# A change to a kernel

A Trainium2 kernel in raw Bass. Each change is traced through the code before it is run; then its result is given, and at the end why.

## The inputs

The reference program's inputs, by name, type and shape:

~~~text
L0_attn_hidden_states: float32 [8, 512, 128]
L0_attn_Wq: float32 [128, 128]
L0_attn_bq: float32 [128]
L0_attn_Wk: float32 [128, 128]
L0_attn_bk: float32 [128]
L0_attn_Wv: float32 [128, 128]
L0_attn_bv: float32 [128]
L0_attn_Wo: float32 [384, 128]
L0_attn_bo: float32 [128]
L0_attn_Wg: float32 [128, 3]
L0_attn_bg: float32 [3]
L0_attn_Wc: float32 [512, 128]
L0_attn_bc: float32 [128]
L0_attn_Ws: float32 [128, 1]
L0_attn_bs: float32 [1]
L0_ffn_Wq: float32 [1024, 128]
L0_ffn_keys: float32 [8, 32, 2, 64]
L0_ffn_W_down: float32 [8192, 128]
L0_ffn_W_up: float32 [8192, 128]
~~~

## The kernel

This version passes the check below. Parts that the changes do not touch are left out, as marked.

~~~python
from contextlib import ExitStack
import concourse.bass as bass
from concourse import mybir
from concourse.alu_op_type import AluOpType as ALU
F32 = mybir.dt.float32
BF16 = mybir.dt.bfloat16
ACT = mybir.ActivationFunctionType
AX_X = mybir.AxisListType.X
P = 128
RATIO = 4
SELECT_K = 64
WINDOW = 32
STEP_W = WINDOW // 2
N_HEADS = 16
COMP, SEL, WIN = range(3)
HEADS = 8
KEYS = 32
DKEY = 64
TOPK = 16
VECS = 2 * HEADS
SLOTS = 22
PAIRS = [(5, 0), (6, 0), (7, 0), (0, 7), (0, 6), (0, 5), (0, 4), (0, 3), (0, 2), (0, 1), (2, 0),
# ... lines 23 to 26 left out
CANDS = len(PAIRS)
THIRDS = CANDS - 1 - 2 * SLOTS
TWO = 2 * CANDS
def before(pair):
    return {(i, j) for i in range(pair[0] + 1) for j in range(pair[1] + 1)}
# ... lines 32 to 38 left out
    runs = []
# ... lines 40 to 49 left out
OUT_SCALE = 256 * 1e5
TAKEN = -1e30
NO_SCORE = -3.3e38
HALF_V = VECS // 2
HALF_H = HEADS // 2
def program(nc, x, wq, bq, wk, bk, wv, bv, wo, bo, wg, bg, wc, bc, ws, bs,
            ffn_wq, ffn_keys, ffn_down, ffn_up, out):
    B, L, D = x.shape
    assert D == P and L % P == 0 and B % 2 == 0
    TB = L // P
    TILES = B * TB
    BLOCKS = L // RATIO
    WPT = P // WINDOW
    WKEYS = STEP_W * (WPT - 1) + WINDOW
    WTOK = STEP_W * WPT * (TB - 1) + WKEYS
    CS = BLOCKS + SELECT_K
    SCALE = float((D // N_HEADS) ** -0.5)
    HK = HEADS * KEYS
    assert TB == 4 and BLOCKS == P and TB * WKEYS + CS <= 512 and 2 * HK <= 512
    ctx = ExitStack()
    with ctx:
        def sb(name, shape, dt=F32):
            return ctx.enter_context(nc.sbuf_tensor(name, shape, dt))
        def bank(name):
            return ctx.enter_context(nc.psum_tensor(name, [P, 512], F32))
        def sem(name):
            return ctx.enter_context(nc.semaphore(name))
# ... lines 77 to 86 left out
        ones_row = sb("ones_row", [1, TB * P])
        rank_row = sb("rank_row", [P, SELECT_K])
        neg_half = sb("neg_half", [P, TILES])
        win_mask = sb("win_mask", [P, TB, WKEYS], BF16)
# ... lines 91 to 116 left out
        mv1 = sb("mv1", [P, TILES, 2])
        var1, rstd1, prod1, nmr1 = (sb(n, [P, TILES]) for n in ("var1", "rstd1", "prod1", "nmr1"))
        geluT = sb("geluT", [TWO, TILES * P])
        z_sb = sb("z_sb", [4 * B, L])
        gexp = sb("gexp", [P, 3, TB, B])
        gsig = sb("gsig", [P, 3, TILES])
        gexp1 = sb("gexp1", [P, 3, TILES])
        gpair, gall, gsum, gnorm = (sb(n, [P, TILES]) for n in ("gpair", "gall", "gsum", "gnorm"))
        gates = sb("gates", [P, 3, TB, B])
        sel_a = sb("sel_a", [B, L])
        sel_b = sb("sel_b", [B, L])
        sel_m = sb("sel_m", [B, 8])
        sel_mask = sb("sel_mask", [B, L])
        sel_cnt = sb("sel_cnt", [B, L])
        sel_rank = sb("sel_rank", [B, L])
        zero_row = sb("zero_row", [B, L])
        rankT = sb("rankT", [P, TB, B])
        pick = sb("pick", [P, TB, SELECT_K])
        qw = sb("qw", [P, L])
        kw, vw = (sb(n, [P, WTOK]) for n in ("kw", "vw"))
        xsel = sb("xsel", [SELECT_K, D])
        csT = sb("csT", [P, CS])
        qcs, kcs, vcs = (sb(n, [P, CS]) for n in ("qcs", "kcs", "vcs"))
        vww = sb("vww", [WKEYS + 1, TB, D])
        vwc = sb("vwc", [P, 2, D])
        nmax = sb("nmax", [P, 6])
        rsum = sb("rsum", [P, 6])
        rinv = sb("rinv", [P, 6])
        rgate = sb("rgate", [P, 6])
        p_win = sb("p_win", [P, TB, WKEYS])
        p_cs = sb("p_cs", [P, CS])
        pT_win = sb("pT_win", [WKEYS + 1, TB, P])
        pT_cs = sb("pT_cs", [P, 2, P])
        spare = sb("spare", [P, 2, TB, D])
        sum2, nmean2, sq2, var2, rstd2, nmr2 = (
            sb(n, [P, TB]) for n in ("sum2", "nmean2", "sq2", "var2", "rstd2", "nmr2"))
        s_norm = [sb(f"s_norm{i}", [P, TB, D]) for i in range(2)]
# ... lines 154 to 178 left out
        y_sb = sb("y_sb", [P, TB, D])
        x_in = [sem(f"x_in{i}") for i in range(4)]
        keys_in, fwq_in, zw_in, down_in, w_late = (
            sem(n) for n in ("keys_in", "fwq_in", "zw_in", "down_in", "w_late"))
        FWQ_DMAS, ZW_DMAS, DOWN_DMAS, LATE_DMAS = 2, 2 + 4, 2, 9 + TB + 1
        bqs_done = sem("bqs_done")
        consts = sem("consts")
        keysT_ready, keysT_out, fold_ready, sim_w_done, expert_of_done, experts_ready, experts_in = (
            sem(n) for n in ("keysT_ready", "keysT_out", "fold_ready", "sim_w_done", "expert_of_done", "experts_ready",
                             "experts_in"))
        gaps_step, gaps_of_done = sem("gaps_step"), sem("gaps_of_done")
        stats1, mean1, norm1_ready, xn_done = (
            sem("stats1"), sem("mean1"), sem("norm1_ready"), [sem("xn_done_even"), sem("xn_done_odd")])
        pool_step = sem("pool_step")
        xt_full, xt_out, side_full, side_out = (sem(n) for n in ("xt_full", "xt_out", "side_full", "side_out"))
        zw_done, z_ready, z_done, gate_ready = (sem(n) for n in ("zw_done", "z_ready", "z_done", "gate_ready"))
        unit_full, unit_out = sem("unit_full"), sem("unit_out")
        sim_ready, sim_top8, sim_used, top_done = sem("sim_ready"), sem("sim_top8"), sem("sim_used"), sem("top_done")
        topT_ready, topT_out, gap_ready, gap_out = (sem(n) for n in ("topT_ready", "topT_out", "gap_ready", "gap_out"))
        slot_gap_done, last8_done, past_done, side_done = (
            sem(n) for n in ("slot_gap_done", "last8_done", "past_done", "side_done"))
        key_done, slot_key_done, key8_done, over_done = (
            sem(n) for n in ("key_done", "slot_key_done", "key8_done", "over_done"))
        out_by_done, drop_done, den_done, rden_done = (
            sem(n) for n in ("out_by_done", "drop_done", "den_done", "rden_done"))
        wgt_done, c_ready, c_out = (sem(n) for n in ("wgt_done", "c_ready", "c_out"))
        act_done, f_ready, tanh_done, f_out = sem("act_done"), sem("f_ready"), sem("tanh_done"), sem("f_out")
        sel_step, rank_out, rankT_ready, rankT_out, pick_done = (
            sem(n) for n in ("sel_step", "rank_out", "rankT_ready", "rankT_out", "pick_done"))
        gate_exp, gate_step, gate_sig, gate_inv = (sem(n) for n in ("gate_exp", "gate_step", "gate_sig", "gate_inv"))
        s_ready, max_done, p_exp, rinv_done, rgate_done, p_scaled = (
            sem(n) for n in ("s_ready", "max_done", "p_exp", "rinv_done", "rgate_done", "p_scaled"))
        out_ready, sums2, mean2, squares2, norm2_step, norm2_ready, s_done = (
            sem(n) for n in ("out_ready", "sums2", "mean2", "squares2", "norm2_step", "norm2_ready", "s_done"))
        y_step, y_free, y_done, y_stored = sem("y_step"), sem("y_free"), sem("y_done"), sem("y_stored")
        X_PARTS = [(0, 1), (1, 2), (2, 4), (4, B)]
        NORM_GROUPS = [(0, 1), (1, 2), (2, 4), (4, 6), (6, B)]
        POOL_NORMS = [1, 2, 4]
        ACT_NORMS = [3, 5, 6, 7]
        assert sorted([0] + POOL_NORMS + ACT_NORMS) == list(range(B))
        M_UNITS = 12
        (U_QW, U_KW, U_VW, U_COMP, U_SEL, U_SELT, U_QK, U_V,
         U_VWW, U_VWC, U_PTW, U_PTC) = range(M_UNITS)
        def m_unit(b, k):
            return M_UNITS * b + k
        x_v = x.rearrange("b (t p) d -> p (b t) d", p=P)
        out_v = out.rearrange("b (t p) d -> p (b t) d", p=P)
        CONSTS = 5 + WPT
        TURNS = TILES + 2 * TB
        tiles = range(TILES)
        rows = range(B)
        block = ctx.enter_context(nc.Block())
        @block.sync
        def _(sp):
# ... lines 233 to 236 left out
            for k, src in enumerate([bs[0:1], bg[0:1], bg[1:2], bg[2:3]]):
                sp.dma_start(bz_sb[k * B:(k + 1) * B, :],
                             src.rearrange("(a n) -> a n", a=1).to_broadcast([B, 1])).then_inc(zw_in, 16)
            for dst, src in ((down_sb, ffn_down), (wup_sb, ffn_up)):
                sp.dma_start(dst[:, :, :], src[0:2 * P, :].rearrange("(k p) d -> p k d", p=P)).then_inc(down_in, 16)
# ... lines 242 to 247 left out
            for j in range(TB):
                sp.dma_start(vww[WKEYS:WKEYS + 1, j, :], bo.rearrange("(a n) -> a n", a=1)).then_inc(w_late, 16)
            sp.wait_ge(consts, CONSTS)
            sp.dma_start(pT_win[WKEYS:WKEYS + 1, :, :], ones_row[:, :].rearrange("a (t p) -> a t p", t=TB)
                         ).then_inc(w_late, 16)
            def store_y(b):
                sp.wait_ge(y_done, b + 1)
                sp.dma_start(out_v[:, bass.ts(b, TB), :], y_sb[:, :, :]).then_inc(y_stored, 16)
# ... lines 256 to 262 left out
        def _(pool):
            steps = [0]
            def step(ins):
                steps[0] += 1
                ins.then_inc(consts, 1)
                pool.wait_ge(consts, steps[0])
            nc.gpsimd.memset(zw_rows[:, :, :, :], 0.0)
            step(nc.gpsimd.memset(keysT[:, :, :, :], 0.0))
# ... lines 271 to 283 left out
            for k in range(2):
                nc.gpsimd.iota(part_id[:, k, :], pattern=[[0, P]], base=k * P, channel_multiplier=1,
                               allow_small_or_imprecise_dtypes=True)
            step(nc.gpsimd.iota(rank_row[:, :], pattern=[[1, SELECT_K]], base=1, channel_multiplier=0,
                                allow_small_or_imprecise_dtypes=True))
            for g, (b0, b1) in enumerate(NORM_GROUPS):
                pool.wait_ge(mean1, b1)
                t = slice(TB * b0, TB * b1)
                nc.gpsimd.tensor_scalar(var1[:, t], mv1[:, t, 1], 1e-5, None, ALU.add).then_inc(pool_step, 1)
                pool.wait_ge(pool_step, 3 * g + 1)
                nc.gpsimd.tensor_tensor(rstd1[:, t], var1[:, t], neg_half[:, t], ALU.pow).then_inc(pool_step, 1)
                pool.wait_ge(pool_step, 3 * g + 2)
                nc.gpsimd.tensor_tensor(prod1[:, t], mv1[:, t, 0], rstd1[:, t], ALU.mult).then_inc(pool_step, 1)
                pool.wait_ge(pool_step, 3 * g + 3)
                nc.gpsimd.tensor_scalar(nmr1[:, t], prod1[:, t], -1.0, None, ALU.mult).then_inc(norm1_ready, 1)
                pool.wait_ge(norm1_ready, g + 1)
                for b in range(b0, b1):
                    if b in POOL_NORMS:
                        for t in range(TB * b, TB * b + TB):
                            last = nc.gpsimd.tensor_scalar(xn_all[:, t, :], x_sb[:, t, :], rstd1[:, t:t + 1],
                                                           nmr1[:, t:t + 1], ALU.mult, ALU.add)
                        last.then_inc(xn_done[b % 2], 1)
            def past_of(n):
                pool.wait_ge(last8_done, n + 1)
                if n >= 1:
                    pool.wait_ge(side_done, n)
                nc.gpsimd.tensor_tensor(past[:, :, :], gap[n % 4][:, :, :],
                                        last8[n % 2][:, :, 7:8].to_broadcast([P, HEADS, CANDS]),
                                        ALU.subtract).then_inc(past_done, 1)
            def keys_of(n):
                pool.wait_ge(side_done, n + 1)
                pool.wait_ge(experts_in, 1)
                if n >= 2:
                    pool.wait_ge(slot_key_done, 2 * n - 2)
                nc.gpsimd.tensor_tensor(key[n % 2][:, :, :], side[:, :, :], order[:, :, :],
                                        ALU.add).then_inc(key_done, 1)
            def over_of(n):
                pool.wait_ge(key8_done, n + 1)
                if n >= 1:
                    pool.wait_ge(out_by_done, n)
                nc.gpsimd.tensor_tensor(over[:, :, :], key[n % 2][:, :, :],
                                        key8[:, :, 7:8].to_broadcast([P, HEADS, CANDS]),
                                        ALU.subtract).then_inc(over_done, 1)
            def drop_of(n):
                pool.wait_ge(out_by_done, n + 1)
                if n >= 1:
                    pool.wait_ge(den_done, n)
                nc.gpsimd.tensor_tensor(drop[:, :, :], gap[n % 4][:, :, :], out_by[:, :, :],
                                        ALU.add).then_inc(drop_done, 1)
            def weigh(n):
                pool.wait_ge(rden_done, n + 1)
                if n >= 2:
                    pool.wait_ge(c_ready, n - 1)
                nc.gpsimd.tensor_tensor(wgt[n % 2][:, :, :], prob[n % 2][:, :, :],
                                        rden[n % 2][:, :].unsqueeze(2).to_broadcast([P, HEADS, CANDS]),
                                        ALU.mult).then_inc(wgt_done, 1)
            def gelu_times_weights(b):
                pool.wait_ge(c_out, b + 1)
                if b >= 1:
                    pool.wait_ge(f_ready, b)
                nc.gpsimd.tensor_tensor(actT[:, :], geluT[:, bass.ts(b, L)], c_sb[:, :],
                                        ALU.mult).then_inc(act_done, 1)
            def sum_gates():
                pool.wait_ge(gate_exp, 1)
                nc.gpsimd.tensor_scalar(gexp1[:, :, :], gexp[:, :, :, :].rearrange("p g t b -> p g (t b)"), 1.0, None,
                                        ALU.add).then_inc(gate_step, 1)
                pool.wait_ge(gate_sig, 1)
                nc.gpsimd.tensor_tensor(gpair[:, :], gsig[:, 0, :], gsig[:, 1, :], ALU.add).then_inc(gate_step, 1)
                pool.wait_ge(gate_step, 2)
                nc.gpsimd.tensor_tensor(gall[:, :], gpair[:, :], gsig[:, 2, :], ALU.add).then_inc(gate_step, 1)
                pool.wait_ge(gate_step, 3)
                nc.gpsimd.tensor_scalar(gsum[:, :], gall[:, :], 1e-6, None, ALU.add).then_inc(gate_step, 1)
            def normalise_gates():
                pool.wait_ge(gate_inv, 1)
                nc.gpsimd.tensor_tensor(gates[:, :, :, :].rearrange("p g t b -> p g (t b)"), gsig[:, :, :],
                                        gnorm[:, :].unsqueeze(1).to_broadcast([P, 3, TILES]),
                                        ALU.mult).then_inc(gate_step, 1)
                pool.wait_ge(gate_step, 5)
            def scale_probs(b):
                pool.wait_ge(rinv_done, b + 1)
                nc.gpsimd.tensor_tensor(rgate[:, 0:TB], rinv[:, 0:TB],
                                        gates[:, WIN, :, bass.ds(b, 1)].rearrange("p t a -> p (t a)"), ALU.mult)
                nc.gpsimd.tensor_tensor(rgate[:, TB:TB + 2], rinv[:, TB:TB + 2],
                                        gates[:, COMP:SEL + 1, 0, bass.ds(b, 1)].rearrange("p g a -> p (g a)"),
                                        ALU.mult).then_inc(rgate_done, 1)
                pool.wait_ge(rgate_done, b + 1)
                nc.gpsimd.tensor_tensor(p_win[:, :, :], p_win[:, :, :],
                                        rgate[:, 0:TB].unsqueeze(2).to_broadcast([P, TB, WKEYS]), ALU.mult)
                nc.gpsimd.tensor_tensor(p_cs[:, 0:BLOCKS], p_cs[:, 0:BLOCKS],
                                        rgate[:, TB:TB + 1].to_broadcast([P, BLOCKS]), ALU.mult)
                nc.gpsimd.tensor_tensor(p_cs[0:SELECT_K, BLOCKS:CS], p_cs[0:SELECT_K, BLOCKS:CS],
                                        rgate[0:SELECT_K, TB + 1:TB + 2].to_broadcast([SELECT_K, SELECT_K]),
                                        ALU.mult).then_inc(p_scaled, 1)
            def norm2(b):
                pool.wait_ge(squares2, b + 1)
                nc.gpsimd.tensor_scalar(var2[:, :], sq2[:, :], 1.0 / D, 4e-6, ALU.mult, ALU.add).then_inc(norm2_step, 1)
                pool.wait_ge(norm2_step, 2 * b + 1)
                nc.gpsimd.tensor_tensor(rstd2[:, :], var2[:, :], neg_half[:, 0:TB], ALU.pow).then_inc(norm2_step, 1)
                pool.wait_ge(norm2_step, 2 * b + 2)
                nc.gpsimd.tensor_tensor(nmr2[:, :], nmean2[:, :], rstd2[:, :], ALU.mult).then_inc(norm2_ready, 1)
            def gate_silu(b):
                pool.wait_ge(f_out, b + 1)
                if b >= 1:
                    pool.wait_ge(y_step, 2 * b)
                nc.gpsimd.tensor_tensor(y1[:, :, :], tanh1_f[:, :, :], half_f[:, :, :], ALU.mult).then_inc(y_step, 1)
            def gate_attention(b):
                pool.wait_ge(y_step, 2 * b + 1)
                pool.wait_ge(s_done, b + 1)
                if b >= 1:
                    pool.wait_ge(y_done, b)
                nc.gpsimd.tensor_tensor(y3[:, :, :], y1[:, :, :], s_norm[b % 2][:, :, :],
                                        ALU.mult).then_inc(y_step, 1)
            def add_input(b):
                pool.wait_ge(y_step, 2 * b + 2)
                pool.wait_ge(y_free, b + 1)
                nc.gpsimd.tensor_tensor(y_sb[:, :, :], y3[:, :, :], x_sb[:, bass.ts(b, TB), :],
                                        ALU.add).then_inc(y_done, 1)
            def turn(n):
                b, j = divmod(n, TB)
                if n - 2 in tiles:
                    past_of(n - 2)
                if n - 3 in tiles:
                    over_of(n - 3)
                if n - 2 in tiles:
                    keys_of(n - 2)
                if j == 0 and b - 2 in rows:
                    gelu_times_weights(b - 2)
                if j == 2 and b - 2 in rows:
                    gate_attention(b - 2)
                if n - 4 in tiles:
                    weigh(n - 4)
                if n - 3 in tiles:
                    drop_of(n - 3)
                if j == 0 and b - 1 in rows:
                    scale_probs(b - 1)
                if j == 1 and b - 2 in rows:
                    gate_silu(b - 2)
                if j == 2 and b - 1 in rows:
                    norm2(b - 1)
                if j == 3 and b - 2 in rows:
                    add_input(b - 2)
                if n == 2:
                    sum_gates()
                if n == 3:
                    normalise_gates()
            for n in range(TURNS):
                turn(n)
        @block.scalar
        def _(act):
            act.dma_start(keys_sb[:, :, :], ffn_keys.rearrange("(t h) k s c -> (h k) t (s c)", t=2)).then_inc(keys_in, 16)
            for half in range(2):
                act.dma_start(fwq_sb[half * DKEY:(half + 1) * DKEY, :, :],
                              ffn_wq[bass.ts(half, HEADS * DKEY), :].rearrange("(h c) d -> c h d", h=HEADS)
                              ).then_inc(fwq_in, 16)
            def norm_rows(b):
                act.wait_ge(norm1_ready, 1 + [b0 <= b < b1 for b0, b1 in NORM_GROUPS].index(True))
                for t in range(TB * b, TB * b + TB):
                    last = nc.scalar.activation(xn_all[:, t, :], x_sb[:, t, :], ACT.Identity,
                                                bias=nmr1[:, t:t + 1], scale=rstd1[:, t:t + 1])
                last.then_inc(xn_done[b % 2], 1)
            act.wait_ge(consts, CONSTS)
            for at, length, i, j, di, dj in pair_runs(HALF_V):
                chosen = bass.AP(ident, (i * TOPK + j) % P, [[P, P], [0, 2], [di * TOPK + dj, length]])
                last = nc.scalar.activation(
                    expert_of[:, i // HALF_V, :].rearrange("p (k c) -> p k c", k=2)[:, :, at:at + length],
                    chosen, ACT.Copy)
            last.then_inc(expert_of_done, 1)
            for b in range(B):
                act.wait_ge(xt_full, b + 1)
                nc.scalar.activation(xT_all[:, bass.ts(b, L)], scratch[b % 2][:, :], ACT.Copy).then_inc(xt_out, 1)
                if b == 0:
                    act.wait_ge(consts, 1)
                    act.wait_ge(zw_in, 16 * ZW_DMAS)
                    for r in range(B):
                        last = nc.scalar.activation(zw_rows[:, r, :, r], zw_sb[:, :], ACT.Copy)
                    last.then_inc(zw_done, 1)
                if b + 2 in ACT_NORMS:
                    norm_rows(b + 2)
            def take_topT(n):
                act.wait_ge(topT_ready, n + 1)
                nc.scalar.activation(topT[:, :], t_bank[:, 0:2 * P], ACT.Copy).then_inc(topT_out, 1)
            def take_gaps(n):
                act.wait_ge(gap_ready, n + 1)
                if n >= 4:
                    act.wait_ge(drop_done, n - 3)
                nc.scalar.activation(gap[n % 4][:, :, :].rearrange("p h c -> p (h c)"), t_bank[:, 0:HEADS * CANDS],
                                     ACT.Copy).then_inc(gap_out, 1)
            act.wait_ge(z_ready, 1)
            nc.scalar.activation(z_sb[:, :], z_bank[0:4 * B, :], ACT.Identity, bias=bz_sb[:, 0:1]).then_inc(z_done, 1)
            take_topT(0)
            act.wait_ge(experts_ready, 1)
            nc.scalar.activation(downT[:, :], c_bank[:, 0:TWO], ACT.Copy)
            nc.scalar.activation(order[:, :, :], c_bank[:, P:P + CANDS].unsqueeze(1).to_broadcast([P, HEADS, CANDS]),
                                 ACT.Copy, scale=1.0 / (TOPK * TOPK))
            nc.scalar.activation(up_sb[:, :], c_bank[0:TWO, 2 * P:3 * P], ACT.Copy).then_inc(experts_in, 1)
            take_gaps(0)
            for b in range(B):
# ... lines 481 to 483 left out
            act.wait_ge(w_late, 16 * LATE_DMAS)
            nc.scalar.activation(bqs_sb[:, :], bq_sb[:, :], ACT.Copy, scale=SCALE).then_inc(bqs_done, 1)
            act.wait_ge(bqs_done, 1)
            act.wait_ge(gate_ready, 1)
            nc.scalar.activation(gexp[:, :, :, :],
                                 z_bank[:, 0:4 * TILES].rearrange("p (t g b) -> p g t b", g=4, b=B)[:, 1:4, :, :],
                                 ACT.Exp, scale=-1.0).then_inc(gate_exp, 1)
            def side_of(n):
                act.wait_ge(past_done, n + 1)
                if n >= 1:
                    act.wait_ge(key_done, n)
                nc.scalar.activation(side[:, :, :], past[:, :, :], ACT.Sign).then_inc(side_done, 1)
            def out_by_of(n):
                act.wait_ge(over_done, n + 1)
                if n >= 1:
                    act.wait_ge(drop_done, n)
                nc.scalar.activation(out_by[:, :, :], over[:, :, :], ACT.Relu, scale=OUT_SCALE).then_inc(out_by_done, 1)
            def exps(n):
                d = n % 2
                act.wait_ge(drop_done, n + 1)
                if n >= 2:
                    act.wait_ge(wgt_done, n - 1)
                    act.wait_ge(rden_done, n - 1)
                for h in range(HEADS):
                    last = nc.scalar.activation(prob[d][:, h, :], drop[:, h, :], ACT.Exp, scale=-1.0,
                                                accum_out=den[d][:, h:h + 1])
                last.then_inc(den_done, 1)
            def unit(b, k, outs):
                act.wait_ge(unit_full, m_unit(b, k) + 1)
                for dst, cols, bias, scale in outs:
                    src = scratch[k % 2][0:dst.shape[0], cols:cols + dst.shape[1]]
                    if bias is None:
                        last = nc.scalar.activation(dst, src, ACT.Copy)
                    else:
                        last = nc.scalar.activation(dst, src, ACT.Identity, bias=bias[:, 0:1], scale=scale)
                last.then_inc(unit_out, 1)
            def row_sums(b):
                act.wait_ge(out_ready, b + 1)
                for j in range(TB):
                    last = nc.scalar.activation(spare[:, 0, j, :], out_bank[:, bass.ts(j, D)], ACT.Identity,
                                                accum_out=sum2[:, j:j + 1])
                last.then_inc(sums2, 1)
            def row_squares(b):
                act.wait_ge(sums2, b + 1)
                nc.scalar.activation(nmean2[:, :], sum2[:, :], ACT.Copy, scale=-1.0 / D).then_inc(mean2, 1)
                act.wait_ge(mean2, b + 1)
                for j in range(TB):
                    last = nc.scalar.activation(spare[:, 1, j, :], out_bank[:, bass.ts(j, D)], ACT.Square,
                                                bias=nmean2[:, j:j + 1], accum_out=sq2[:, j:j + 1])
                last.then_inc(squares2, 1)
            def norm_attention(b):
                act.wait_ge(norm2_ready, b + 1)
                if b >= 2:
                    act.wait_ge(y_step, 2 * (b - 2) + 2)
                for j in range(TB):
                    last = nc.scalar.activation(s_norm[b % 2][:, j, :], out_bank[:, bass.ts(j, D)], ACT.Identity,
                                                bias=nmr2[:, j:j + 1], scale=rstd2[:, j:j + 1])
                last.then_inc(s_done, 1)
            def weights_out(b):
                act.wait_ge(c_ready, TB * b + TB)
                if b >= 1:
                    act.wait_ge(act_done, b)
                nc.scalar.activation(c_sb[:, :], c_bank[0:TWO, :], ACT.Copy).then_inc(c_out, 1)
            def silu_parts(b):
                act.wait_ge(f_ready, b + 1)
                if b >= 1:
                    act.wait_ge(y_step, 2 * b - 1)
                f_v = f_bank[:, :].rearrange("p (t d) -> p t d", t=TB)
                nc.scalar.activation(tanh_f[:, :, :], f_v, ACT.Tanh, scale=0.5).then_inc(tanh_done, 1)
                nc.scalar.activation(half_f[:, :, :], f_v, ACT.Copy, scale=0.5)
                act.wait_ge(tanh_done, b + 1)
                nc.scalar.activation(tanh1_f[:, :, :], tanh_f[:, :, :], ACT.Identity, bias=1.0).then_inc(f_out, 1)
            def take_queries(b):
                act.wait_ge(unit_full, m_unit(b, U_QW) + 1)
                overlap = bass.AP(scratch[U_QW % 2], 0, [[512, P], [STEP_W, L // WINDOW], [1, WINDOW]])
                nc.scalar.activation(qw[:, :].rearrange("p (w t) -> p w t", t=WINDOW), overlap, ACT.Identity,
                                     bias=bqs_sb[:, 0:1], scale=SCALE).then_inc(unit_out, 1)
            def take_values(b):
                unit(b, U_VWW, [(vww[0:WKEYS, :, :].rearrange("p t d -> p (t d)"), 0, None, 1.0)])
                unit(b, U_VWC, [(vwc[:, :, :].rearrange("p t d -> p (t d)"), 0, None, 1.0)])
            def attention_exps(b):
                act.wait_ge(max_done, b + 1)
                for g in range(TB):
                    nc.scalar.activation(p_win[:, g, :], s_bank[:, bass.ts(g, WKEYS)], ACT.Exp,
                                         bias=nmax[:, g:g + 1], accum_out=rsum[:, g:g + 1])
                nc.scalar.activation(p_cs[:, 0:BLOCKS], s_bank[:, TB * WKEYS:TB * WKEYS + BLOCKS], ACT.Exp,
                                     bias=nmax[:, TB:TB + 1], accum_out=rsum[:, TB:TB + 1])
                nc.scalar.activation(p_cs[0:SELECT_K, BLOCKS:CS],
                                     s_bank[0:SELECT_K, TB * WKEYS + BLOCKS:TB * WKEYS + CS], ACT.Exp,
                                     bias=nmax[0:SELECT_K, TB + 1:TB + 2],
                                     accum_out=rsum[0:SELECT_K, TB + 1:TB + 2]).then_inc(p_exp, 1)
            def take_probs(b):
                unit(b, U_PTW, [(pT_win[0:WKEYS, :, :].rearrange("p t q -> p (t q)"), 0, None, 1.0)])
                unit(b, U_PTC, [(pT_cs[:, 0, :], 0, None, 1.0),
                                (pT_cs[0:SELECT_K, 1, 0:SELECT_K], P, None, 1.0)])
            def take_rank():
                act.wait_ge(rankT_ready, 1)
                nc.scalar.activation(rankT[:, :, :], f_bank[:, 0:TILES].rearrange("p (t b) -> p t b", b=B),
                                     ACT.Copy).then_inc(rankT_out, 1)
            def turn(n):
                b, j = divmod(n, TB)
                now, past_row = b in rows, b - 1 in rows
                if j == 3 and now:
                    unit(b, U_COMP, [(csT[:, 0:BLOCKS], 0, bc_sb, 1.0)])
                if n - 2 in tiles:
                    side_of(n - 2)
                if j == 3 and now:
                    unit(b, U_SEL, [(xsel[:, :], 0, None, 1.0)])
                if j == 1 and past_row:
                    unit(b - 1, U_PTW, [(pT_win[0:WKEYS, :, :].rearrange("p t q -> p (t q)"), 0, None, 1.0)])
                if n >= 2 and n - 1 in tiles:
                    take_topT(n - 1)
                if j == 3 and now:
                    unit(b, U_SELT, [(csT[:, BLOCKS:CS], 0, None, 1.0)])
                if j == 1 and past_row:
                    unit(b - 1, U_PTC, [(pT_cs[:, 0, :], 0, None, 1.0),
                                        (pT_cs[0:SELECT_K, 1, 0:SELECT_K], P, None, 1.0)])
                if j == 0 and b - 2 in rows:
                    weights_out(b - 2)
                if n - 3 in tiles:
                    out_by_of(n - 3)
                if j == 0 and past_row:
                    attention_exps(b - 1)
                if j == 2 and past_row:
                    row_sums(b - 1)
                if j == 2 and now:
                    unit(b, U_KW, [(kw[:, :], 0, bk_sb, 1.0)])
                if n >= 2 and n - 1 in tiles:
                    take_gaps(n - 1)
                if j == 0 and past_row:
                    unit(b - 1, U_V, [(vcs[:, :], 0, bv_sb, 1.0)])
                    take_values(b - 1)
                if j == 1 and b - 2 in rows:
                    silu_parts(b - 2)
                if j == 1 and now:
                    take_queries(b)
                if j == 2 and past_row:
                    row_squares(b - 1)
                if j == 2 and now:
                    unit(b, U_VW, [(vw[:, :], 0, bv_sb, 1.0)])
                if j == 3 and past_row:
                    norm_attention(b - 1)
                if j == 3 and now:
                    unit(b, U_QK, [(qcs[:, :], 0, bqs_sb, SCALE), (kcs[:, :], CS, bk_sb, 1.0)])
                if n - 3 in tiles:
                    exps(n - 3)
                if n == 1:
                    take_rank()
            for n in range(TURNS):
                turn(n)
        @block.vector
        def _(dve):
            def stats_of(src, st, mv, counter, before, done):
                for j in range(TB):
                    last = nc.vector.bn_stats(st[:, j, :], src(j))
                last.then_inc(counter, 1)
                dve.wait_ge(counter, before + 1)
                for j in range(TB):
                    last = nc.vector.bn_aggr(mv[:, j, :], st[:, j, :])
                last.then_inc(done, 1)
            def row_stats(b):
                t = TB * b
                stats_of(lambda j: x_sb[:, t + j, :], st1[:, t:t + TB, :], mv1[:, t:t + TB, :], stats1, b, mean1)
            dve.wait_ge(x_in[0], 16)
            row_stats(0)
            dve.wait_ge(x_in[1], 16)
            row_stats(1)
            dve.wait_ge(consts, 1)
            dve.wait_ge(keysT_ready, 1)
            for half in range(2):
                c = slice(half * DKEY, (half + 1) * DKEY)
                last = nc.vector.tensor_copy(keysT[c, :, half, :], f_bank[c, 0:HK].rearrange("p (h k) -> p h k", k=KEYS))
            last.then_inc(keysT_out, 1)
            dve.wait_ge(consts, 3)
            for at, length, i, j, di, dj in pair_runs():
                last = nc.vector.tensor_tensor(rank_sum[:, :, at:at + length],
# ... lines 660 to 666 left out
            for t in range(TB):
                last = nc.vector.tensor_scalar(xn_all[:, t, :], x_sb[:, t, :], rstd1[:, t:t + 1],
                                               nmr1[:, t:t + 1], ALU.mult, ALU.add)
            last.then_inc(xn_done[0], 1)
            dve.wait_ge(gaps_step, 2)
            nc.vector.tensor_tensor(gaps_of[:, :, :], rank_first[:, :].unsqueeze(2).to_broadcast([P, HALF_H, CANDS]),
                                    rank_sum[:, :, :], ALU.subtract).then_inc(gaps_of_done, 1)
            for b in range(2, B):
# ... lines 675 to 681 left out
            def invert_sums(n):
                d = n % 2
                dve.wait_ge(den_done, n + 1)
                if n >= 2:
                    dve.wait_ge(wgt_done, n - 1)
                nc.vector.reciprocal(rden[d][:, :], den[d][:, :]).then_inc(rden_done, 1)
# ... lines 688 to 708 left out
            def next_8(n, h):
                dve.wait_ge(sim_used, 2 * n + 1 + h)
                for v in range(h * HALF_V, (h + 1) * HALF_V):
                    last = nc.vector.max(top[n % 2][:, v, 8:16], rest[:, v, :])
                last.then_inc(top_done, 1)
            def gaps_of_pairs(n):
                dve.wait_ge(gap_out, n + 1)
                if n >= 1:
                    dve.wait_ge(last8_done, n)
                first = t_bank[:, 0:HEADS * CANDS].rearrange("p (h c) -> p h c", c=CANDS)[:, :, 0:SLOTS]
                nc.vector.tensor_tensor(slot_gap[:, :, :], first, gap[n % 4][:, :, SLOTS:2 * SLOTS],
                                        ALU.min).then_inc(slot_gap_done, 1)
            def gaps_of_thirds(n):
                dve.wait_ge(slot_gap_done, 2 * n + 1)
                nc.vector.tensor_tensor(slot_gap[:, :, 0:THIRDS], slot_gap[:, :, 0:THIRDS],
                                        gap[n % 4][:, :, 2 * SLOTS:CANDS - 1], ALU.min).then_inc(slot_gap_done, 1)
            def last_gaps(n):
                dve.wait_ge(slot_gap_done, 2 * n + 2)
                if n >= 2:
                    dve.wait_ge(past_done, n - 1)
                for h in range(HEADS):
                    last = nc.vector.max(last8[n % 2][:, h, :], slot_gap[:, h, :])
                last.then_inc(last8_done, 1)
            def keys_of_pairs(n):
                dve.wait_ge(key_done, n + 1)
                if n >= 1:
                    dve.wait_ge(key8_done, n)
                k = key[n % 2]
                nc.vector.tensor_tensor(slot_key[:, :, :], k[:, :, 0:SLOTS], k[:, :, SLOTS:2 * SLOTS],
                                        ALU.min).then_inc(slot_key_done, 1)
            def keys_of_thirds(n):
                dve.wait_ge(slot_key_done, 2 * n + 1)
                nc.vector.tensor_tensor(slot_key[:, :, 0:THIRDS], slot_key[:, :, 0:THIRDS],
                                        key[n % 2][:, :, 2 * SLOTS:CANDS - 1], ALU.min).then_inc(slot_key_done, 1)
            def last_keys(n):
                dve.wait_ge(slot_key_done, 2 * n + 2)
                if n >= 1:
                    dve.wait_ge(over_done, n)
                for h in range(HEADS):
                    last = nc.vector.max(key8[:, h, :], slot_key[:, h, :])
                last.then_inc(key8_done, 1)
            def chain(n_done, ins):
                ins.then_inc(sel_step, 1)
                dve.wait_ge(sel_step, n_done)
            def select_tokens(n):
                d = n % 2
                dve.wait_ge(sim_ready, n + 1)
                dve.wait_ge(topT_ready, n - 1)
                dve.wait_ge(z_done, 1)
                dve.wait_ge(consts, CONSTS)
                k = 0
                src, dst = z_sb[0:B, :], sel_a
                for r in range(SELECT_K // 8):
                    nc.vector.max(sel_m[:, :], src[:, :]).then_inc(sel_step, 1)
                    nc.vector.max(top[d][:, 2 * r, 0:8], sim_bank[d][:, bass.ts(2 * r, KEYS)])
                    dve.wait_ge(sel_step, k + 1)
                    nc.vector.match_replace(out=dst[:, :], in_to_replace=sel_m[:, :],
                                            in_values=src[:, :], imm_value=NO_SCORE).then_inc(sel_step, 1)
                    last = nc.vector.max(top[d][:, 2 * r + 1, 0:8], sim_bank[d][:, bass.ts(2 * r + 1, KEYS)])
                    if 2 * (r + 1) % HALF_V == 0:
                        last.then_inc(sim_top8, 1)
                    k += 2
                    dve.wait_ge(sel_step, k)
                    src, dst = dst, (sel_b if dst is sel_a else sel_a)
                k += 1
                chain(k, nc.vector.tensor_scalar(sel_mask[:, :], src[:, :], NO_SCORE, None, ALU.is_equal))
                k += 1
                chain(k, nc.vector.tensor_tensor_scan(sel_cnt[:, :], sel_mask[:, :], zero_row[0:B, :], 0.0,
                                                      ALU.add, ALU.add))
                nc.vector.tensor_tensor(sel_rank[:, :], sel_cnt[:, :], sel_mask[:, :], ALU.mult).then_inc(rank_out, 1)
            def invert_gates():
                dve.wait_ge(gate_step, 1)
                nc.vector.reciprocal(gsig[:, :, :], gexp1[:, :, :]).then_inc(gate_sig, 1)
            def invert_gate_sums():
                dve.wait_ge(gate_step, 4)
                nc.vector.reciprocal(gnorm[:, :], gsum[:, :]).then_inc(gate_inv, 1)
            def pick_matrix(b):
                nc.vector.tensor_tensor(pick[:, :, :], rank_row[:, :].unsqueeze(1).to_broadcast([P, TB, SELECT_K]),
                                        rankT[:, :, bass.ds(b, 1)].to_broadcast([P, TB, SELECT_K]),
                                        ALU.is_equal).then_inc(pick_done, 1)
            def inverse_row_sums(b):
                dve.wait_ge(p_exp, b + 1)
                nc.vector.reciprocal(rinv[:, :], rsum[:, :]).then_inc(rinv_done, 1)
            def maxima(b):
                dve.wait_ge(s_ready, b + 1)
                nc.vector.tensor_reduce(nmax[:, 0:TB], s_bank[:, 0:TB * WKEYS].rearrange("p (g k) -> p g k", g=TB),
                                        AX_X, ALU.max, negate=True)
                nc.vector.tensor_reduce(nmax[:, TB:TB + 1], s_bank[:, TB * WKEYS:TB * WKEYS + BLOCKS], AX_X, ALU.max,
                                        negate=True)
                nc.vector.tensor_reduce(nmax[0:SELECT_K, TB + 1:TB + 2],
                                        s_bank[0:SELECT_K, TB * WKEYS + BLOCKS:TB * WKEYS + CS], AX_X, ALU.max,
                                        negate=True).then_inc(max_done, 1)
            def turn(n):
                b, j = divmod(n, TB)
                sorts = n in tiles
                if sorts and n != 2:
                    first_8(n)
                if n - 4 in tiles:
                    invert_sums(n - 4)
                if j == 0 and b - 1 in rows:
                    maxima(b - 1)
                if sorts:
                    strike_8(n, 3)
                    strike_8(n, 0)
                    strike_8(n, 1)
                if n - 2 in tiles:
                    keys_of_pairs(n - 2)
                if sorts:
                    next_8(n, 0)
                    strike_8(n, 2)
                if j == 0 and b - 1 in rows:
                    inverse_row_sums(b - 1)
                if n >= 2 and n - 1 in tiles:
                    gaps_of_pairs(n - 1)
                if sorts:
                    next_8(n, 1)
                if n >= 2 and n - 1 in tiles:
                    gaps_of_thirds(n - 1)
                if n - 2 in tiles:
                    keys_of_thirds(n - 2)
                if j == 2 and b in rows:
                    if b == 0:
                        dve.wait_ge(rankT_out, 1)
                    pick_matrix(b)
                if n >= 2 and n - 1 in tiles:
                    last_gaps(n - 1)
                if n - 2 in tiles:
                    last_keys(n - 2)
                if n == 1:
                    select_tokens(2)
                    gaps_of_pairs(0)
                    gaps_of_thirds(0)
                    last_gaps(0)
                if n == 2:
                    invert_gates()
                if n == 3:
                    invert_gate_sums()
            for n in range(TURNS):
                turn(n)
        @block.tensor
        def _(pe):
            mm = nc.tensor.matmul
# ... lines 851 to 861 left out
            def fill(u, parity, after=None):
                if u >= 2:
                    pe.wait_ge(unit_out, u - 1)
                if after is not None:
                    pe.wait_ge(unit_out, after + 1)
                return scratch[parity]
            def transpose_rows(b):
                pe.wait_ge(xn_done[b % 2], b // 2 + 1)
                if b >= 2:
                    pe.wait_ge(xt_out, b - 1)
                for j in range(TB):
                    last = nc.tensor.transpose(scratch[b % 2][:, bass.ts(j, P)], xn_all[:, TB * b + j, :], ident[:, :])
                last.then_inc(xt_full, 1)
            def logits(b):
                pe.wait_ge(xt_out, b + 1)
                return mm(z_bank[0:4 * B, :], zw_rows[:, b, :, :].rearrange("p g r -> p (g r)"),
                          xT_all[:, bass.ts(b, L)], start=(b == 0), stop=(b == B - 1))
            def hidden(b):
                if b >= 2:
                    pe.wait_ge(side_out, b - 1)
                mm(side_bank[b % 2][0:TWO, :], downT[:, :], xT_all[:, bass.ts(b, L)],
                   start=True, stop=True).then_inc(side_full, 1)
            def scores(n):
                pe.wait_ge(xt_out, n // TB + 1)
                if n >= 2:
                    pe.wait_ge(sim_used, 2 * n - 2)
                mm(sim_bank[n % 2][:, :], xT_all[:, bass.ts(n, P)], sim_w[:, :],
                   start=True, stop=True).then_inc(sim_ready, 1)
# ... lines 890 to 898 left out
            def pair_gaps(n):
                pe.wait_ge(topT_out, n + 1)
                for k in range(2):
                    last = mm(t_bank[:, bass.ts(k, HALF_H * CANDS)], topT[:, bass.ts(k, P)],
                              gaps_of[:, :, :].rearrange("p h c -> p (h c)"), start=True, stop=True)
                last.then_inc(gap_ready, 1)
            def expert_weights(n):
                pe.wait_ge(wgt_done, n + 1)
                if n >= TB and n % TB == 0:
                    pe.wait_ge(c_out, n // TB)
                for h in range(0, HEADS, 2):
                    last = mm(c_bank[0:TWO, bass.ts(n % TB, P)], wgt[n % 2][:, h:h + 2, :].rearrange("p h c -> p (h c)"),
                              ident[:, :], start=(h == 0), stop=(h == HEADS - 2))
                last.then_inc(c_ready, 1)
            def experts_out(b):
                pe.wait_ge(act_done, b + 1)
                if b >= 1:
                    pe.wait_ge(f_out, b)
                for j in range(TB):
                    last = mm(f_bank[:, bass.ts(j, D)], actT[:, bass.ts(j, P)], up_sb[:, :], start=True, stop=True)
                last.then_inc(f_ready, 1)
            def project_window(b, k, w):
                o = fill(m_unit(b, k), k % 2)
                mm(o[:, 0:WTOK], w[:, :], xT_all[:, bass.ds(b * L, WTOK)],
                   start=True, stop=True).then_inc(unit_full, 1)
            def project_blocks(b):
                o = fill(m_unit(b, U_COMP), U_COMP % 2)
                rows = xT_all[:, bass.ts(b, L)].rearrange("p (c r) -> p r c", r=RATIO)
                for r in range(RATIO):
                    last = mm(o[:, 0:BLOCKS], wc_sb[:, r, :], rows[:, r, :], start=(r == 0), stop=(r == RATIO - 1))
                last.then_inc(unit_full, 1)
            def project_selected(b):
                pe.wait_ge(pick_done, b + 1)
                o = fill(m_unit(b, U_SEL), U_SEL % 2)
                for j in range(TB):
                    last = mm(o[0:SELECT_K, 0:D], pick[:, j, :],
                              xn_all[:, bass.ds(b * TB + j, 1), :].rearrange("p a d -> p (a d)"),
                              start=(j == 0), stop=(j == TB - 1))
                last.then_inc(unit_full, 1)
            def transpose_selected(b):
                o = fill(m_unit(b, U_SELT), U_SELT % 2, m_unit(b, U_SEL))
                nc.tensor.transpose(o[:, 0:SELECT_K], xsel[:, :], ident[0:SELECT_K, 0:SELECT_K]).then_inc(unit_full, 1)
            def project_pairs(b):
                o = fill(m_unit(b, U_QK), U_QK % 2, m_unit(b, U_SELT))
                mm(o[:, 0:CS], wq_sb[:, :], csT[:, :], start=True, stop=True)
                mm(o[:, CS:2 * CS], wk_sb[:, :], csT[:, :], start=True, stop=True).then_inc(unit_full, 1)
            def project_values(b):
                o = fill(m_unit(b, U_V), U_V % 2)
                mm(o[:, 0:CS], wv_sb[:, :], csT[:, :], start=True, stop=True).then_inc(unit_full, 1)
            def attention_scores(b):
                pe.wait_ge(unit_out, m_unit(b, U_QK) + 1)
                if b == 0:
                    pe.wait_ge(gate_exp, 1)
# ... lines 952 to 963 left out
            def values_out(b):
                o = fill(m_unit(b, U_VWW), U_VWW % 2)
                for g in range(TB):
                    k0 = g * WPT * STEP_W
                    last = mm(o[0:WKEYS, bass.ts(g, D)], vw[:, k0:k0 + WKEYS], wo_sb[:, WIN, :], start=True, stop=True)
                last.then_inc(unit_full, 1)
            def block_values_out(b):
                o = fill(m_unit(b, U_VWC), U_VWC % 2)
                mm(o[:, 0:D], vcs[:, 0:BLOCKS], wo_sb[:, COMP, :], start=True, stop=True)
                mm(o[0:SELECT_K, D:2 * D], vcs[:, BLOCKS:CS], wo_sb[:, SEL, :], start=True, stop=True).then_inc(unit_full, 1)
            def transpose_probs(b):
                pe.wait_ge(p_scaled, b + 1)
# ... lines 976 to 981 left out
                nc.tensor.transpose(o[0:SELECT_K, P:P + SELECT_K], p_cs[0:SELECT_K, BLOCKS:CS],
                                    ident[0:SELECT_K, 0:SELECT_K]).then_inc(unit_full, 1)
            def attention_out(b):
                pe.wait_ge(unit_out, m_unit(b, U_PTC) + 1)
                for j in range(TB):
                    o = out_bank[:, bass.ts(j, D)]
# ... lines 988 to 994 left out
            def turn(n):
                b, j = divmod(n, TB)
                now, past_row = b in rows, b - 1 in rows
                if n >= 2 and n - 1 in tiles:
                    top_columns(n - 1)
                if j == 0 and past_row:
                    attention_scores(b - 1)
                    project_values(b - 1)
                    values_out(b - 1)
                if j == 1 and past_row:
                    transpose_probs(b - 1)
                if j == 1 and b - 2 in rows:
                    experts_out(b - 2)
                if j == 2 and past_row:
                    attention_out(b - 1)
                if j == 2 and now:
                    project_window(b, U_KW, wk_sb)
                if j == 3 and now:
                    transpose_selected(b)
                if n >= 2 and n - 1 in tiles:
                    pair_gaps(n - 1)
                if j == 0 and past_row:
                    block_values_out(b - 1)
                if j == 2 and now:
                    project_window(b, U_VW, wv_sb)
                if j == 3 and now:
                    project_pairs(b)
                if n >= 2 and n + 1 in tiles:
                    scores(n + 1)
                if j == 1 and now:
                    project_window(b, U_QW, wq_sb)
                if j == 2 and now:
                    project_blocks(b)
                    project_selected(b)
                if n - 4 in tiles:
                    expert_weights(n - 4)
                if n == 1:
                    pe.wait_ge(rank_out, 1)
                    for t in range(TB):
                        last = nc.tensor.transpose(f_bank[:, bass.ts(t, B)], sel_rank[:, bass.ts(t, P)], ident[0:B, 0:B])
                    last.then_inc(rankT_ready, 1)
            pe.wait_ge(consts, CONSTS)
            fold_weights()
            transpose_rows(0)
# ... lines 1039 to 1077 left out
_INS = ["L0_attn_hidden_states", "L0_attn_Wq", "L0_attn_bq", "L0_attn_Wk", "L0_attn_bk", "L0_attn_Wv",
        "L0_attn_bv", "L0_attn_Wo", "L0_attn_bo", "L0_attn_Wg", "L0_attn_bg", "L0_attn_Wc", "L0_attn_bc",
        "L0_attn_Ws", "L0_attn_bs", "L0_ffn_Wq", "L0_ffn_keys", "L0_ffn_W_down", "L0_ffn_W_up"]
def kernel(**inputs):
# ... lines 1082 to 1086 left out
    for name in _INS:
        a = np.ascontiguousarray(inputs[name])
        arrays[f"in_{name}"] = a
        args.append(nc.dram_tensor(f"in_{name}", a.shape, mybir.dt.from_np(a.dtype), kind="ExternalInput").ap())
    shape = inputs["L0_attn_hidden_states"].shape
    args.append(nc.dram_tensor("out_0", shape, F32, kind="ExternalOutput").ap())
# ... lines 1093 to 1096 left out
~~~

## The check

Each version is built for the chip and then run in the instruction-level simulator with its race detector on. The run must end, and the outputs must be finite and agree with the reference within bounds. A version can fail by a data race, a semaphore race, a deadlock, NaN or inf, wrong values, a read of memory that it has not written, or a refusal by the build. The simulator fills memory that was never written with NaN and refuses most reads of bytes that still belong to an earlier tile.

## Change 1, to the kernel above

~~~diff
--- before.py
+++ after.py
@@ -303,6 +303,17 @@
                             last = nc.gpsimd.tensor_scalar(xn_all[:, t, :], x_sb[:, t, :], rstd1[:, t:t + 1],
                                                            nmr1[:, t:t + 1], ALU.mult, ALU.add)
                         last.then_inc(xn_done[b % 2], 1)
+            def rank_tokens():
+                pool.wait_ge(sel_step, 2 * (SELECT_K // 8) + 2)
+                nc.gpsimd.tensor_tensor(sel_rank[:, :], sel_cnt[:, :], sel_mask[:, :], ALU.mult).then_inc(rank_out, 1)
+            def pick_matrix(b):
+                if b == 0:
+                    pool.wait_ge(rankT_out, 1)
+                else:
+                    pool.wait_ge(unit_out, m_unit(b - 1, U_SEL) + 1)
+                nc.gpsimd.tensor_tensor(pick[:, :, :], rank_row[:, :].unsqueeze(1).to_broadcast([P, TB, SELECT_K]),
+                                        rankT[:, :, bass.ds(b, 1)].to_broadcast([P, TB, SELECT_K]),
+                                        ALU.is_equal).then_inc(pick_done, 1)
             def past_of(n):
                 pool.wait_ge(last8_done, n + 1)
                 if n >= 1:
@@ -418,6 +429,8 @@
                     scale_probs(b - 1)
                 if j == 1 and b - 2 in rows:
                     gate_silu(b - 2)
+                if j == 2 and b in rows:
+                    pick_matrix(b)
                 if j == 2 and b - 1 in rows:
                     norm2(b - 1)
                 if j == 3 and b - 2 in rows:
@@ -426,6 +439,7 @@
                     sum_gates()
                 if n == 3:
                     normalise_gates()
+            rank_tokens()
             for n in range(TURNS):
                 turn(n)
         @block.scalar
@@ -775,17 +789,12 @@
                 k += 1
                 chain(k, nc.vector.tensor_tensor_scan(sel_cnt[:, :], sel_mask[:, :], zero_row[0:B, :], 0.0,
                                                       ALU.add, ALU.add))
-                nc.vector.tensor_tensor(sel_rank[:, :], sel_cnt[:, :], sel_mask[:, :], ALU.mult).then_inc(rank_out, 1)
             def invert_gates():
                 dve.wait_ge(gate_step, 1)
                 nc.vector.reciprocal(gsig[:, :, :], gexp1[:, :, :]).then_inc(gate_sig, 1)
             def invert_gate_sums():
                 dve.wait_ge(gate_step, 4)
                 nc.vector.reciprocal(gnorm[:, :], gsum[:, :]).then_inc(gate_inv, 1)
-            def pick_matrix(b):
-                nc.vector.tensor_tensor(pick[:, :, :], rank_row[:, :].unsqueeze(1).to_broadcast([P, TB, SELECT_K]),
-                                        rankT[:, :, bass.ds(b, 1)].to_broadcast([P, TB, SELECT_K]),
-                                        ALU.is_equal).then_inc(pick_done, 1)
             def inverse_row_sums(b):
                 dve.wait_ge(p_exp, b + 1)
                 nc.vector.reciprocal(rinv[:, :], rsum[:, :]).then_inc(rinv_done, 1)
@@ -826,10 +835,6 @@
                     gaps_of_thirds(n - 1)
                 if n - 2 in tiles:
                     keys_of_thirds(n - 2)
-                if j == 2 and b in rows:
-                    if b == 0:
-                        dve.wait_ge(rankT_out, 1)
-                    pick_matrix(b)
                 if n >= 2 and n - 1 in tiles:
                     last_gaps(n - 1)
                 if n - 2 in tiles:
~~~

### Trace

1. Hunks in order.
 - Pool gains `rank_tokens`: waits `sel_step`, reads `sel_cnt` and `sel_mask`, writes `sel_rank`, increments `rank_out`.
 - Pool gains `pick_matrix`: waits `rankT_out` or `unit_out`, reads `rank_row` and `rankT`, writes `pick`, increments `pick_done`.
 - Pool `turn` calls `pick_matrix(b)` at j == 2, before `norm2(b - 1)`.
 - Pool calls `rank_tokens()` before its turn loop.
 - Vector loses the `sel_rank` product, `pick_matrix`, and the call with its `rankT_out` wait.

2. Does `2 * (SELECT_K // 8) + 2` name the end of the scan? SELECT_K // 8 is 8, so the wait is for 18. In `select_tokens`, round 0 raises `sel_step` to 1 by max and 2 by match_replace; round 4 gives 9 and 10; round 7 gives 15 and 16. The tensor_scalar is then chained at 17 and the scan at 18. The interleaved maxima into `top[d]` increment only `sim_top8`. Vector waits on each step before the next increment, and nothing printed adds an increment beyond 18. At 18 both `sel_mask` and `sel_cnt` are complete. The count is exact.

3. Can the early `rank_tokens()` lock the machine? It holds Pool after its norms and before turn 0. Pool turns 0 and 1 contain nothing: n-2, n-3 and n-4 are no tiles, b-1 and b-2 are no rows. The first Pool work is `past_of(0)` in turn 2. `select_tokens(2)` stands in Vector turn 1, so Vector must reach it without Pool's turns. Its waits are `sim_ready` 3, `topT_ready` 1, `z_done` 1 and `consts`. `z_done` rests on `xn_done`, whose Pool share (rows 1, 2, 4) is issued before `rank_tokens`. Vector turns 0 and 1 call `first_8`, `strike_8` and `next_8`, not `keys_of_pairs` or `invert_sums`. `first_8` and `strike_8` are partly left out and unchanged. The same `rank_out` wait in PE turn 1 is now met one engine later; nothing Pool skipped is needed meanwhile.

4. Is `sel_rank` safe? It is [B, L] fp32 in SBUF, read by PE only after `pe.wait_ge(rank_out, 1)`. The increment sits on the Pool product itself, so it marks completion. Vector never rewrites `sel_cnt` or `sel_mask`, because `select_tokens` is called once. The f_bank handoff keeps its chain: Vector to Pool by `sel_step`, Pool to PE by `rank_out`.

5. First trip of `pick_matrix`: b = 0, Pool turn 2. `rankT` is written by `take_rank` at ACT turn 1, and `rankT_out` 1 covers it; it is never written again. `rank_row` came from a Pool iota followed by `step(...)`, which waits on `consts`. That matters because the Trainium skill's GPSIMD Engine Reference warns that consecutive Pool instructions are no barrier between cores; the explicit wait closes it. Each product element uses its own partition anyway.

6. Can `pick` for row b overwrite data that PE still reads for row b-1? The wait is `unit_out >= m_unit(b - 1, U_SEL) + 1`: 5 for b = 1, 41 for b = 4, 77 for b = 7. U_SEL is index 4. ACT order per row is QW at j=1, KW and VW at j=2, COMP, SEL, SELT, QK at j=3, V, VWW, VWC at the next j=0, then PTW and PTC at the following j=1, ahead of the next `take_queries`. Thus the fifth increment of row 0 is the evacuation of SEL. It follows `unit_full`, placed on the last of the four matmuls reading `pick`; the TensorE page says matmuls complete in program order. The overwrite is ordered, with only ACT incrementing `unit_out`.

7. Does the new position form a cycle? Turn 2: before the pick, Pool runs `past_of(0)` (Vector turn 1) and `keys_of(0)` (ACT `side_of(0)`, start of turn 2). `take_rank` ended ACT turn 1. PE meets `pick_done` in `project_selected(0)`, after `top_columns`, `pair_gaps` and `scores(3)`, so Vector and ACT have their PE inputs. `sum_gates`, which needs Vector's last call in turn 2, comes after the pick. No cycle there.

8. Middle trip n = 18, b = 4. Pool first needs `past_of(16)`, `over_of(15)`, `keys_of(16)`, `gate_attention(2)`, `weigh(14)`, `drop_of(15)`. The latest producers are ACT `out_by_of(15)` and Vector `invert_sums(14)` in turn 18. ACT reaches the former after `take_topT(17)`, fed by PE's opening `top_columns(17)`, before `project_selected(4)`. Vector reaches the latter after `first_8(18)`, whose `scores(18)` belongs to PE turn 17. `unit_out` 41 dates from ACT turn 15. The pick precedes `norm2(3)`, so it does not wait on `row_squares`. The last trip, n = 30, b = 7, has the same shape; `scores(31)` precedes the PE wait.

9. Did PE rely on Vector's clock carried by `pick_done`? It used to prove that Vector had passed `gaps_of_thirds`. That happened once per four turns, while t_bank, `top` and sim_bank are reused every tile or two, so it cannot have guarded the other turns. `scores` waits `sim_used`; s_bank reads by `maxima` reach PE through `max_done`, ACT and `unit_out`; the guard inside `top_columns` is left out, and no claim is made on it.

10. Did Vector rely on the removed `rankT_out` wait? Its only use of `rankT` moved. f_bank's next writer, `experts_out(0)`, waits `act_done` 1, issued by Pool in turn 8 after Pool's own `rankT_out` wait in turn 2. That order remains, directly through Pool.

11. Are the operands legal? All are SBUF fp32: [B, L], and [P, TB, SELECT_K] with a step-0 broadcast, as `tensor_tensor`, an instruction the GPSIMD page describes. No PSUM operand is touched. The Trainium skill does not say whether GPSIMD takes `is_equal`; that is a small remaining build risk. The result is 0 or 1, so rounding does not alter it. No tensor is added.

12. The riskiest access is Pool's rewrite of `pick` while PE may read the previous row; `pool.wait_ge(unit_out, m_unit(b - 1, U_SEL) + 1)` closes it. The early `rank_tokens` is closed by Pool's empty turns 0 and 1. With no fault found in the printed lines, the forecast is a pass; residual risk is the left-out PE waits and the compare op on GPSIMD.

Verdict before the run: it passes the check (chance of passing: 86 in 100).

### Result

The version was refused by the build.

~~~text
AssertionError: tensor_tensor on nc.gpsimd: is_equal with in0 dt.float32, in1 dt.float32 and out dt.float32 has no Pool-engine datapath: with a floating-point out the Pool engine runs only pow, or add, subtract and mult on floating-point inputs (neuron-cc: NCC_IBIR766 "the Pool engine only supports pow/add/subtract/mult for float TensorTensor", or NCC_IXCG966 / NCC_IXCG083 when in0 is a 32- or 64-bit integer); use nc.vector.tensor_tensor
  line 262, in program: @block.gpsimd
  line 444, in _: turn(n)
  line 433, in turn: pick_matrix(b)
  line 314, in pick_matrix: nc.gpsimd.tensor_tensor(pick[:, :, :], rank_row[:, :].unsqueeze(1).to_broadcast([P, TB, SELECT_K]),
~~~

## Trying a fix

The build refuses `tensor_tensor` with `is_equal` on `nc.gpsimd`: with a floating-point output, that instruction runs only pow, add, subtract and mult on Pool. The message leads through `turn(n)` to `pick_matrix(b)`, whose `pick`, `rank_row` and `rankT` are all fp32. Change 1 set this off by moving the comparison from `nc.vector` with its operator unchanged; step 11 left that operator open as a build risk. The product in `rank_tokens` uses `ALU.mult`, and no other moved line compares. A repair that keeps `pick_matrix` on Pool must supply the comparison in another Pool form. For fixed `t` and `b`, `rankT` holds one value per partition, so `tensor_scalar` can compare `rank_row` with it, once for each of the TB = 4 tiles. Returning `pick_matrix` to Vector would undo half the move.

~~~diff
--- before.py
+++ after.py
@@ -312,7 +312,8 @@
                 else:
                     pool.wait_ge(unit_out, m_unit(b - 1, U_SEL) + 1)
-                nc.gpsimd.tensor_tensor(pick[:, :, :], rank_row[:, :].unsqueeze(1).to_broadcast([P, TB, SELECT_K]),
-                                        rankT[:, :, bass.ds(b, 1)].to_broadcast([P, TB, SELECT_K]),
-                                        ALU.is_equal).then_inc(pick_done, 1)
+                for t in range(TB):
+                    last = nc.gpsimd.tensor_scalar(pick[:, t, :], rank_row[:, :], rankT[:, t, b:b + 1], None,
+                                                   ALU.is_equal)
+                last.then_inc(pick_done, 1)
             def past_of(n):
                 pool.wait_ge(last8_done, n + 1)
~~~

The refused instruction is gone. The new one has the operand form of the Pool norms: a tensor and a [P, 1] fp32 scalar. Its four writes cover `pick`, and only the last raises `pick_done`, as `xn_done` is raised there, so PE's counts stand. The existing waits precede all four writes. The main risk is that Pool's `tensor_scalar` also refuses `is_equal`; the message limits only `tensor_tensor`. A race hidden by the build failure is less likely. Chance of passing: 80 in 100.

The patched version passed the check.

The run confirms that `tensor_scalar` with `is_equal` and a [P, 1] scalar builds on Pool, and that the whole version passes; it was not run on a chip. The patch cures the fault for the check. Both moves to Pool and their waits stay, at the price of four instructions per row where one stood. Mending on `nc.vector`, as the message advises, would have taken `pick_matrix` back.

## Why change 1 failed

The rule comes from the build's message: on Pool, the operator of a `tensor_tensor` is judged together with the dtypes of its inputs and output. Here `sb(...)` gives all three tensors its default `F32`. In the passing kernel the same comparison stood on `nc.vector`, outside that rule. The rule is one of the instruction form too: the run accepts the comparison on Pool as a `tensor_scalar`.

On a chip. The build refuses this version, so no program exists and nothing reaches a chip.

The trace in hindsight. Step 11 went wrong. It called the compare "a small remaining build risk" and offered as support that `tensor_tensor` is an instruction the GPSIMD page describes. That page shows `TENSOR_TENSOR` with add; naming the instruction does not license every ALU operation at every dtype. Step 12 then left the compare among the residual risks, and its forecast of a pass was wrong.

The printed code held a hint. Every Pool `tensor_tensor` in the printed lines of the passing kernel uses add, subtract, mult or pow, while `is_equal` occurs there only on `nc.vector`; some Pool lines are left out. That pattern proves nothing by itself, but it singled out the one new combination of operation and engine as deserving more than a small risk.

The count of 18 for `sel_step` in step 2 and the counts of 5, 41 and 77 for `unit_out` in step 6 recount correctly. The refused build never reached the ordering they argue; the patched version keeps those waits and passed.

To carry over. When a `tensor_tensor` moves from the Vector engine to Pool, check its ALU operation together with its input and output dtypes: by the message, a float-output one on Pool may be only pow, or add, subtract and mult on float inputs, so `is_equal` with a float output is refused in that form.
